# Reworked attention prologue: per-slice loads and projections, scans over four PSUM banks, and row splits and copies redistributed across engines

A Trainium2 kernel in raw Bass, reviewed for correctness before it was run.

## The reference

~~~python
import numpy as np
import jax
import jax.numpy as jnp
def _softmax(x, axis=-1):
    return jax.nn.softmax(x, axis=axis)
def _gelu(x):
    return jax.nn.gelu(x, approximate=True)
def _silu(x):
    return jax.nn.silu(x)
def _sigmoid(x):
    return jax.nn.sigmoid(x)
def _layernorm(x, axis=-1, eps=1e-5):
    m = jnp.mean(x, axis=axis, keepdims=True)
    v = jnp.var(x, axis=axis, keepdims=True)
    return (x - m) / jnp.sqrt(v + eps)
def _scatter_add(tgt, idx, src, axis=0):
    return tgt.at[idx].add(src)
def _segment_sum(src, seg, n):
    return jax.ops.segment_sum(src, seg, n)
kernel_name = 'mk_conv_seq_d2_conv_nchw256_7ca1c2'
def setup_inputs(seed: int = 0):
    np.random.seed(seed)
    _w = jnp.asarray
    def _rec_inputs():
        import jax
        import jax.numpy as jnp
        _gk = jax.random.key(seed)
        x = -0.0002928 + 1 * jax.random.normal(jax.random.fold_in(_gk, 1), (4, 256, 64, 64), jnp.float32)
        return x
    x = _rec_inputs()
    def _L0_conv_setup():
        import jax, jax.numpy as jnp
        import numpy as np
        key = jax.random.key(seed)
        k1, k2, k3 = jax.random.split(key, 3)
        B, C, H, W = (4, 256, 64, 64)
        K = max(C // 16, 8)
        x = jax.random.normal(k1, (B, C, H, W), dtype=jnp.float32)
        w1 = jax.random.normal(k2, (K, C), dtype=jnp.float32) * (1.0 / np.sqrt(C))
        b1 = jax.random.normal(k3, (K,), dtype=jnp.float32) * 0.01
        return {'x': x, 'w1': w1, 'b1': b1}
    _L0_conv_all = _L0_conv_setup()
    _L0_conv_in = {k: v for k, v in _L0_conv_all.items() if k in ('w1', 'b1', )}
    del _L0_conv_all
    def _L1_conv_setup():
        import jax, jax.numpy as jnp
        import numpy as np
        EPS = 1e-05
        def _binary_act(x):
            sgn = jnp.sign(x)
            ax = jnp.clip(x, -1.0, 1.0)
            out3 = jnp.where(ax < 0, ax * ax + 2.0 * ax, -ax * ax + 2.0 * ax)
            return jax.lax.stop_gradient(sgn - out3) + out3
        def _binarize_weights(w):
            alpha = jax.lax.stop_gradient(jnp.mean(jnp.abs(w), axis=(1, 2, 3), keepdims=True))
            cw = jnp.clip(w, -1.0, 1.0)
            return jax.lax.stop_gradient(alpha * jnp.sign(w) - cw) + cw
        def _block(x, weights, gamma, beta):
            a = _binary_act(x)
            bw = _binarize_weights(weights)
            y = jax.lax.conv_general_dilated(a, bw, window_strides=(1, 1), padding=((1, 1), (1, 1)), dimension_numbers=('NCHW', 'OIHW', 'NCHW'))
            mu = jnp.mean(y, axis=(0, 2, 3), keepdims=True)
            var = jnp.mean((y - mu) ** 2, axis=(0, 2, 3), keepdims=True)
            yhat = (y - mu) * jax.lax.rsqrt(var + EPS)
            out = yhat * gamma[None, :, None, None] + beta[None, :, None, None]
            return out + x
        key = jax.random.key(seed)
        k1, k2 = jax.random.split(key)
        N, C, H, W = (32, 256, 56, 56)
        x = jax.random.normal(k1, (N, C, H, W), dtype=jnp.float32)
        weights = jax.random.normal(k2, (C, C, 3, 3), dtype=jnp.float32) * 0.001
        gamma = jnp.ones((C,), dtype=jnp.float32)
        beta = jnp.zeros((C,), dtype=jnp.float32)
        return {'x': x, 'weights': weights, 'gamma': gamma, 'beta': beta}
    _L1_conv_all = _L1_conv_setup()
    _L1_conv_in = {k: v for k, v in _L1_conv_all.items() if k in ('weights', 'gamma', 'beta', )}
    del _L1_conv_all
    return {
        "x": x,
        "L0_conv_w1": _L0_conv_in["w1"],
        "L0_conv_b1": _L0_conv_in["b1"],
        "L1_conv_weights": _L1_conv_in["weights"],
        "L1_conv_gamma": _L1_conv_in["gamma"],
        "L1_conv_beta": _L1_conv_in["beta"],
    }
def reference(x, L0_conv_w1, L0_conv_b1, L1_conv_weights, L1_conv_gamma, L1_conv_beta):
    import jax
    import jax.numpy as jnp
    def _L0_conv_ref(x, w1, b1):
        import jax, jax.numpy as jnp
        import numpy as np
        B, C, H, W = x.shape
        N = H * W
        xf = x.reshape(B, C, N)
        f = jnp.einsum('kc,bcn->bkn', w1, xf) + b1[None, :, None]
        energy = jnp.einsum('bkn,bkm->bnm', f, f)
        attention = jax.nn.softmax(energy, axis=-1)
        out = jnp.einsum('bcm,bnm->bcn', xf, attention)
        out = out.reshape(B, C, H, W)
        return x + out * 0.1
    def _L1_conv_ref(x, weights, gamma, beta):
        import jax, jax.numpy as jnp
        import numpy as np
        EPS = 1e-05
        def _binary_act(x):
            sgn = jnp.sign(x)
            ax = jnp.clip(x, -1.0, 1.0)
            out3 = jnp.where(ax < 0, ax * ax + 2.0 * ax, -ax * ax + 2.0 * ax)
            return jax.lax.stop_gradient(sgn - out3) + out3
        def _binarize_weights(w):
            alpha = jax.lax.stop_gradient(jnp.mean(jnp.abs(w), axis=(1, 2, 3), keepdims=True))
            cw = jnp.clip(w, -1.0, 1.0)
            return jax.lax.stop_gradient(alpha * jnp.sign(w) - cw) + cw
        def _block(x, weights, gamma, beta):
            a = _binary_act(x)
            bw = _binarize_weights(weights)
            y = jax.lax.conv_general_dilated(a, bw, window_strides=(1, 1), padding=((1, 1), (1, 1)), dimension_numbers=('NCHW', 'OIHW', 'NCHW'))
            mu = jnp.mean(y, axis=(0, 2, 3), keepdims=True)
            var = jnp.mean((y - mu) ** 2, axis=(0, 2, 3), keepdims=True)
            yhat = (y - mu) * jax.lax.rsqrt(var + EPS)
            out = yhat * gamma[None, :, None, None] + beta[None, :, None, None]
            return out + x
        return _block(x, weights, gamma, beta)
    def _gn(v, G=32, eps=1e-5):
        B_, C_, H_, W_ = v.shape
        g = v.reshape(B_, G, C_ // G, H_, W_)
        m = jnp.mean(g, axis=(2, 3, 4), keepdims=True)
        s = jnp.var(g, axis=(2, 3, 4), keepdims=True)
        return ((g - m) / jnp.sqrt(s + eps)).reshape(v.shape)
    def _ln_c(v, eps=1e-6):
        m = jnp.mean(v, axis=1, keepdims=True)
        s = jnp.var(v, axis=1, keepdims=True)
        return (v - m) / jnp.sqrt(s + eps)
    def _ln_t(v, eps=1e-5):
        m = jnp.mean(v, axis=-1, keepdims=True)
        s = jnp.var(v, axis=-1, keepdims=True)
        return (v - m) / jnp.sqrt(s + eps)
    def _to_tokens(v):
        B_, C_, H_, W_ = v.shape
        return v.reshape(B_, C_, H_ * W_).transpose(0, 2, 1)
    def _from_tokens(t, like):
        B_, C_, H_, W_ = like.shape
        return t.transpose(0, 2, 1).reshape(B_, C_, H_, W_)
    x = _L0_conv_ref(x, L0_conv_w1, L0_conv_b1)
    x = _L1_conv_ref(x, L1_conv_weights, L1_conv_gamma, L1_conv_beta)
    return x
_drawn_inputs = setup_inputs
def setup_inputs(seed=0):
    import zlib
    import numpy as np
    out = dict(_drawn_inputs(seed))
    spreads = {'L1_conv_gamma': (1.0, 0.2), 'L1_conv_beta': (0.0, 0.1)}
    factors = {'L0_conv_b1': 3.862}
    for name, (base, spread) in spreads.items():
        noise = np.random.default_rng([zlib.crc32(name.encode()), seed]).standard_normal(out[name].shape)
        drawn = base * np.exp(spread * noise) if base else spread * noise
        out[name] = jnp.asarray(drawn.astype(out[name].dtype))
    for name, factor in factors.items():
        out[name] = (out[name] * factor).astype(out[name].dtype)
    return out
~~~

## The kernel before

This version passed the check below.

Parts that the change does not touch are left out, as marked.

~~~python
from contextlib import ExitStack
import numpy as np
import concourse.bass as bass
from concourse import mybir
F32 = mybir.dt.float32
F32R = mybir.dt.float32r
BF16 = mybir.dt.bfloat16
I16 = mybir.dt.int16
ALU = mybir.AluOpType
ACT = mybir.ActivationFunctionType
AX = mybir.AxisListType
ds = bass.ds
NB, C, H, W = 4, 256, 64, 64
N = H * W
CT = C // 128
KF = 16
SPLIT_A = (1, 1, 2, 2, 1, 3)
SPLIT_B = (1, 2, 1, 2, 3, 1)
KE = KF * len(SPLIT_A)
KS = KE + 3
MT = N // 128
QC = 256
QT = QC // 128
CH = N // QC
GM = 4
G = MT // GM
RP = 4
SC = 512
SCN = QT * N // SC
SL = N // 512
XQ = 4
PROJECT_AT = (2, 4)
WC = 4
DEN = 10.0
EPS = 1e-5
TAPS = 9
PW = W + 2
UR = 16
UN = H // UR
UP = UR // 2
VK = 4
VLEN = VK * CT * UP * PW
PADLEN = CT * (UR + 2) * PW
# ... lines 44 to 83 left out
def load_x2(sp, x2d, b, to, sems):
    view = x2d.rearrange("(t p n) -> t p n", p=128, n=CT * QC)
    per = CH // UN
    for k in range(UN):
        for c in range(CT):
            t0 = 1 + b * CH + k * per
            sp.dma_start(to[:, c, k * UR * W:(k + 1) * UR * W].rearrange("p (j n) -> p j n", n=QC),
                         view[t0:t0 + per, :, c * QC:(c + 1) * QC].rearrange("j p n -> p j n")
                         ).then_inc(sems[k], 16)
def sign_unit(nc, act, b, u, r, r_in, due, pads, signed):
    lo, hi = max(u * UR - 1, 0), min((u + 1) * UR + 1, H)
    for k in range(lo // UR, (hi - 1) // UR + 1):
        act.wait_ge(r_in[k], due)
    row = lo - (u * UR - 1)
    for c in range(CT):
# ... lines 99 to 101 left out
def transform_unit(nc, pad, v, v_done):
# ... lines 103 to 105 left out
    nc.gpsimd.tensor_tensor(v[:, 2], d[2], d[1], ALU.subtract)
    nc.gpsimd.tensor_tensor(v[:, 3], d[1], d[3], ALU.subtract).then_inc(v_done, 1)
def attention(nc, x, w1r, cols, ident, wn, wt, x2d, shared):
    xn, An, Bn, fw, tab, wk, al, sems = shared
# ... lines 110 to 113 left out
    V = [v_view(An), v_view(Bn)]
    sw = [xn[:, c, TAPS * C:TAPS * C * 3 // 2].bitcast(BF16).rearrange("p (t o) -> p t o", o=C) for c in range(CT)]
    with ExitStack() as ctx:
        def sb(name, shape, dt):
            return ctx.enter_context(nc.sbuf_tensor(name, shape, dt))
        def ps(name, shape, dt=F32):
            return ctx.enter_context(nc.psum_tensor(name, shape, dt))
        def sem(name):
            return ctx.enter_context(nc.semaphore(name))
        xh = sb("xh", [128, MT, C + 2], F32R)
        xl = sb("xl", [128, MT, C], F32R)
        A = sb("A", [128, N], BF16)
        Bq = sb("Bq", [128, N], BF16)
        P = sb("P", [128, 2, GM * QC], F32)
        Ph = sb("Ph", [128, RP, GM, QC], F32R)
        Pl = sb("Pl", [128, RP, GM, QC], F32R)
        w1s = sb("w1s", [128, CT, 128], F32)
        col = sb("col", [128, 8], F32)
        idf = sb("idf", [128, 128], F32)
        idb = sb("idb", [128, 128], BF16)
        pm = sb("pm", [128, SCN], F32)
        negm = sb("negm", [128, QT], F32)
        ms = sb("ms", [128, 3 * QT], BF16)
        mr = sb("mr", [128, 2, QT], F32)
        mrow = sb("mrow", [3 * QT, 128], BF16)
        rd = sb("rd", [128, QT], F32)
        xs = sb("xs", [128, QT, C], F32)
        x2t = sb("x2t", [128, QT, C], F32)
        x2s = sb("x2s", [128, CT, QC], F32)
        pe2 = [ps(f"pe2_{k}", [128, GM * QC]) for k in range(2)]
        acc = [ps(f"acc_{i}", [128, 512]) for i in range(QT)]
        misc = [ps(f"misc_{k}", [128, 512]) for k in range(2)]
        outer_done = sem("outer_done")
        inner_done = sem("inner_done")
        const_in = sem("const_in")
        idb_done = sem("idb_done")
        fill_done = sem("fill_done")
        x_in = [sem(f"x_in{k}") for k in range(XQ)]
        f_filled = sem("f_filled")
        f_copied = sem("f_copied")
        split_step = sem("split_step")
        ab_done = sem("ab_done")
        border_done = sem("border_done")
        scan_filled = sem("scan_filled")
        scan_reduced = sem("scan_reduced")
        neg_done = sem("neg_done")
        ms_step = sem("ms_step")
        ms_done = sem("ms_done")
        m_filled = sem("m_filled")
        m_copied = sem("m_copied")
        m_stored = sem("m_stored")
        xt_filled = sem("xt_filled")
        xh_done = sem("xh_done")
        xl_done = sem("xl_done")
# ... lines 168 to 180 left out
        def _(sp):
            sp.dma_start(w1s[:], w1r.rearrange("(t p) k -> p t k", p=128)).then_inc(const_in, 16)
            sp.dma_start(col[:], cols).then_inc(const_in, 16)
            sp.dma_start(idf[:], ident).then_inc(const_in, 16)
            def load_x(at):
                batch = x[ds(at, C * N)].rearrange("(t p n) -> p t n", p=128, n=N)
                for k in range(XQ):
                    sp.dma_start(xn[:, :, k * (N // XQ):(k + 1) * (N // XQ)],
                                 batch[:, :, k * (N // XQ):(k + 1) * (N // XQ)]).then_inc(x_in[k], 16)
            def store_shift(due, dst):
                sp.wait_ge(m_copied, due)
                sp.dma_start(dst, mrow[:, :]).then_inc(m_stored, 16)
            def store_x2(due, at):
                sp.wait_ge(back_copied, due)
                sp.dma_start(x2d[ds(at, C * QC)].rearrange("(p n) -> p n", p=128),
                             x2s[:, :, :].rearrange("p c n -> p (c n)")).then_inc(x2_stored, 16)
            load_x(0)
            store_shift(1, Bn[KE:KS, 0:QC].rearrange("k (i c) -> k i c", i=QT))
            def ahead(value):
                return value if isinstance(value, int) else sp.snap(value)
            def chunk(b, j, parts):
                t = b * CH + j
                shift_due, back_due, x2_at = ahead(t + 2), ahead(t + 1), ahead(t * (C * QC))
                if "border" in parts:
                    dst = Bn[KE:KS, 0:QC]
                else:
                    dst = Bq[KE:KS, ds(ahead((j + 1) * QC), QC)] if "last" not in parts else None
                if "spread" in parts:
                    spread_due, x_at = ahead((b + 1) * (MT // 2)), ahead((b + 1) * (C * N))
                store_x2(back_due, x2_at)
                if "last" not in parts:
                    store_shift(shift_due, dst.rearrange("k (i c) -> k i c", i=QT))
                if "spread" in parts:
                    sp.wait_ge(xt_filled, spread_due)
                    if isinstance(b, int):
                        for c in range(CT):
                            sp.dma_start(xn[:, c, 0:TAPS * C], wt[c]).then_inc(w_in, 16)
                    else:
                        load_x(x_at)
                if "weights" in parts:
                    sp.wait_ge(w_signed, CT)
                    for c in range(CT):
                        sp.dma_start(xn[:, c, 0:TAPS * C], wn[c]).then_inc(w_in, 16)
                if "alpha" in parts:
                    sp.wait_ge(al_done, CT)
                    sp.wait_ge(wk_done, 1)
                    load_x2(sp, x2d, 0, xn, r0_in)
            walk(sp, chunk)
            store_x2(NB * CH + 1, NB * CH * C * QC)
            sp.wait_ge(x2_stored, 16 * (NB * CH + 1) + 1)
        @block.tensor
        def _(pe):
            pe.wait_ge(const_in, 48)
            pe.wait_ge(idb_done, 1)
            held = {0: None, 1: None}
            def take(bank):
                if held[bank]:
                    pe.wait_ge(*held[bank])
            def project(s, sl, half, bank):
                take(bank)
                for c in range(CT):
                    mm = pe.matmul(misc[bank][:, 0:256], w1s[:, c, :], xn[:, c, ds(sl * 512 + half * 256, 256)],
                                   start=c == 0, stop=c == CT - 1)
                mm.then_inc(f_filled, 1)
                held[bank] = (f_copied, s * 2 + (half + 1))
            def scan(T, i, q0, bank, a, bq):
                take(bank)
                mc = i // QT
                pe.matmul(misc[bank][:], a[0:KE, ds(q0 + (i % QT) * 128, 128)],
                          bq[0:KE, mc * SC:(mc + 1) * SC], start=True, stop=True).then_inc(scan_filled, 1)
                held[bank] = (scan_reduced, T * SCN + i + 1)
            def shift(T, bank):
                pe.wait_ge(ms_done, T + 1)
                take(bank)
                pe.transpose(misc[bank][0:3 * QT, 0:64].bitcast(BF16), ms[:, :], idb[:, :]).then_inc(m_filled, 1)
                held[bank] = (m_copied, T + 1)
            def back(t, bank):
                pe.wait_ge(evac_done, t * 2 + 2)
                take(bank)
                for c in range(CT):
                    for i in range(QT):
                        mm = pe.transpose(misc[bank][:, c * QC + i * 128:c * QC + (i + 1) * 128],
                                          x2t[:, i, c * 128:(c + 1) * 128], idf[:, :])
                mm.then_inc(back_filled, 1)
                held[bank] = (back_copied, t + 1)
            def spread(b, k, bank):
                take(bank)
                for h in range(2):
                    for c in range(CT):
                        m = 2 * k + h
                        mm = pe.transpose(misc[bank][:, h * C + c * 128:h * C + (c + 1) * 128],
                                          xn[:, c, m * 128:(m + 1) * 128], idf[:, :])
                mm.then_inc(xt_filled, 1)
                held[bank] = (xl_done, b * (MT // 2) + k + 1)
            def energy(g, c0):
                for k in range(GM):
                    m = g * GM + k
                    mm = pe.matmul(pe2[g % 2][:, k * QC:(k + 1) * QC], A[0:KS, m * 128:(m + 1) * 128],
                                   Bq[0:KS, ds(c0, QC)], start=True, stop=True)
                mm.then_inc(e_done, 1)
            def attend(t, g, between):
                for i in range(QT):
                    for k in range(GM):
# ... lines 284 to 288 left out
                        m = g * GM + k
                        first, last = g == 0 and k == 0, g == G - 1 and k == GM - 1
                        ph = Ph[:, g % RP, k, i * 128:(i + 1) * 128]
                        pl = Pl[:, g % RP, k, i * 128:(i + 1) * 128]
                        pe.matmul(acc[i][:, 0:C + 2], ph, xh[:, m, :], start=first, stop=False)
                        pe.matmul(acc[i][:, 0:C], ph, xl[:, m, :], start=False, stop=False)
                        mm = pe.matmul(acc[i][:, 0:C + 2], pl, xh[:, m, :], start=False, stop=last)
                        if last and i < QT - 1:
                            mm.then_inc(acc_done, 1)
                        if k == GM - 1 and i == QT - 1:
                            mm.then_inc(av_done, 1)
            pe.wait_ge(fill_done, 1)
            for s in range(SL + 1):
                if s < SL:
                    if s % (SL // XQ) == 0:
                        pe.wait_ge(x_in[s // (SL // XQ)], 16)
                    for half in range(2):
                        project(s, s, half, half)
                if s > 0:
                    pe.wait_ge(ab_done, 4 * s + 1)
                    for i in range(QT):
                        scan(0, (s - 1) * QT + i, 0, i % 2, An, Bn)
            shift(0, 0)
            for i in range(SCN):
                scan(1, i, QC, (i + 1) % 2, An, Bn)
            spread(0, 0, 0)
            pe.wait_ge(border_done, 2)
            energy(0, 0)
            spread(0, 1, 1)
            energy(1, 0)
            def chunk(b, j, parts):
                t = b * CH + j
                items = items_of(parts)
                if "last" in parts:
                    held[0], held[1] = (back_copied, t), (m_copied, t + 1)
                elif "spread" in parts:
                    for k in range(2):
                        held[k] = (xl_done, b * (MT // 2) + (k + 1))
                else:
                    for k in range(2):
                        held[k] = (scan_reduced, (t + 1) * SCN + (SCN - 1 + k))
                for g in range(G):
                    if "last" not in parts or g < G - 2:
                        pe.wait_ge(ph_done, t * G + (g + 1))
                        if g < G - 2:
                            energy(g + 2, j * QC)
                        else:
                            if g == G - 2:
                                pe.wait_ge(m_stored, (t + 2) * 16)
                            if "border" in parts and g == G - 2:
                                pe.wait_ge(border_done, (b + 2) * 2)
                            energy(g + 2 - G, 0 if "border" in parts else (j + 1) * QC)
                    def between(slot):
                        for at, kind, k, bank in items[g]:
                            if at != slot:
                                continue
                            if kind == "xt" and "border" in parts:
                                for q in range(XQ):
                                    pe.wait_ge(x_in[q], (b + 2) * 16)
                                spread(b + 1, k, bank)
                            elif kind == "xt":
# ... lines 350 to 354 left out
                            elif kind == "project":
                                for q in range(XQ if k == 0 else 0):
                                    pe.wait_ge(x_in[q], (b + 2) * 16)
                                project((b + 1) * SL + (j - 3), j - 3, k, bank)
                            elif "scan_next" in parts:
# ... lines 360 to 369 left out
        def _(act):
            def exps(q, g):
                act.wait_ge(e_done, q + 1)
                if not (isinstance(q, int) and q < 2):
                    act.wait_ge(pl_done, q - 1)
                nc.scalar.activation(P[:, g % 2, :], pe2[g % 2][:], ACT.Exp)
                if not (isinstance(q, int) and q < 2):
                    act.wait_ge(av_done, q - 1)
                nc.scalar.activation(Ph[:, g % RP, :, :].rearrange("p k n -> p (k n)"), pe2[g % 2][:],
                                     ACT.Exp).then_inc(ph_done, 1)
            def project(s, half, bank):
                n = slice(half * 256, (half + 1) * 256)
                act.wait_ge(f_filled, s * 2 + (half + 1))
                if not (isinstance(s, int) and s == 0):
                    act.wait_ge(ab_done, s * 4 + (2 * half - 1))
                nc.scalar.activation(Fp[0:KS, n], misc[bank][0:KS, 0:256], ACT.Identity, bias=col[0:KS, 0:1])
                nc.scalar.activation(f1[0:KS, n], misc[bank][0:KS, 0:256], ACT.Identity,
                                     bias=col[0:KS, 0:1]).then_inc(f_copied, 1)
            def spread(b, k, bank, seen):
                act.wait_ge(xt_filled, b * (MT // 2) + k + 1)
                act.wait_ge(xs_done, seen + 1)
                nc.scalar.copy(xh[:, 2 * k:2 * k + 2, 0:C],
                               misc[bank][:].rearrange("p (m c) -> p m c", m=2)).then_inc(xh_done, 1)
            def back(t, bank):
                act.wait_ge(back_filled, t + 1)
                act.wait_ge(x2_stored, t * 16 + 1)
                nc.scalar.copy(x2s[:, :, :].rearrange("p c n -> p (c n)"), misc[bank][:]).then_inc(back_copied, 1)
            act.wait_ge(const_in, 48)
            for s in range(SL):
                for half in range(2):
                    project(s, half, half)
            for k in range(2):
                spread(0, k, k, 0)
                exps(k, k)
            def chunk(b, j, parts):
                t = b * CH + j
                items = items_of(parts)
                for g in range(G):
                    if "last" not in parts or g < G - 2:
                        exps(t * G + (g + 2), (g + 2) % G)
                    for _, kind, k, bank in items[g]:
                        if kind == "xt" and "border" in parts:
                            spread(b + 1, k, bank, b * CH + 2)
                        elif kind == "xt":
                            spread(b, 2 * (g + 1) + k, bank, b * CH)
                        elif kind == "back":
                            back(t, bank)
                        elif kind == "project":
                            project((b + 1) * SL + (j - 3), k, bank)
                    if "weights" in parts and g in (2, 4):
                        act.wait_ge(w_in, 16 * CT)
                        c = g // 4
                        nc.scalar.activation(sw[c].rearrange("p t o -> p (t o)"), xn[:, c, 0:TAPS * C],
                                             ACT.Sign).then_inc(w_signed, 1)
                    if "last" in parts and g >= G - 2:
                        act.wait_ge(pad_zero, 2)
                        sign_unit(nc, act, 0, g - (G - 2), xn, r0_in, 32, pads, signed)
            walk(act, chunk)
            back(NB * CH, 0)
        @block.vector
        def _(dve):
            dve.wait_ge(const_in, 48)
            nc.vector.memset(x2t[:], 0.0).then_inc(evac_done, 2)
            nc.vector.memset(f2[:], 0.0).then_inc(ab_done, 1)
            nc.vector.tensor_copy(idb[:], idf[:]).then_inc(idb_done, 1)
            def split_parts(s, half):
                n = slice(half * 256, (half + 1) * 256)
                dve.wait_ge(f_copied, s * 2 + (half + 1))
                dve.wait_ge(ab_done, s * 4 + (2 * half + 1))
                nc.vector.scalar_tensor_tensor(f2[0:KS, n], f1[0:KS, n], -1.0, Fp[0:KS, n],
                                               ALU.mult, ALU.add).then_inc(split_step, 1)
                nc.vector.scalar_tensor_tensor(ta[0:KS, n], f1[0:KS, n], col[0:KS, 1:2], Fp[0:KS, n],
                                               ALU.mult, ALU.add).then_inc(split_step, 1)
                nc.vector.scalar_tensor_tensor(tb[0:KS, n], f1[0:KS, n], col[0:KS, 3:4], Fp[0:KS, n],
                                               ALU.mult, ALU.add).then_inc(split_step, 1)
            def split_rows(s, sl, half):
                n = slice(half * 256, (half + 1) * 256)
                dve.wait_ge(split_step, s * 6 + (3 * half + 3))
                nc.vector.scalar_tensor_tensor(An[0:KS, ds(sl * 512 + half * 256, 256)], f2[0:KS, n],
                                               col[0:KS, 2:3], ta[0:KS, n], ALU.mult, ALU.add).then_inc(ab_done, 1)
                nc.vector.scalar_tensor_tensor(Bn[0:KS, ds(sl * 512 + half * 256, 256)], f2[0:KS, n],
                                               col[0:KS, 4:5], tb[0:KS, n], ALU.mult, ALU.add).then_inc(ab_done, 1)
            def scan(T, i, bank):
                dve.wait_ge(scan_filled, T * SCN + (i + 1))
                nc.vector.tensor_reduce(pm[:, i:i + 1], misc[bank][:], AX.X, ALU.max).then_inc(scan_reduced, 1)
                if i == SCN - 1:
                    dve.wait_ge(scan_reduced, T * SCN + SCN)
                    dve.wait_ge(ms_done, T)
                    nc.vector.tensor_reduce(negm[:], pm[:].rearrange("p (k i) -> p i k", i=QT), AX.X, ALU.max,
                                            negate=True).then_inc(neg_done, 1)
            def shift(T, bank):
                dve.wait_ge(m_filled, T + 1)
                dve.wait_ge(m_stored, T * 16)
                nc.vector.tensor_copy(mrow[:, :], misc[bank][0:3 * QT, 0:64].bitcast(BF16)).then_inc(m_copied, 1)
            def border(b, t):
                dve.wait_ge(ab_done, (b + 1) * (4 * SL) + 1)
                dve.wait_ge(m_stored, (t + 1) * 16)
                nc.vector.tensor_copy(A[0:KS, :], An[0:KS, 0:N]).then_inc(border_done, 1)
                nc.vector.tensor_copy(Bq[0:KS, :], Bn[0:KS, 0:N]).then_inc(border_done, 1)
            def spread(b, k, bank):
                dve.wait_ge(xh_done, b * (MT // 2) + k + 1)
                nc.vector.tensor_tensor(xl[:, 2 * k:2 * k + 2, :], misc[bank][:].rearrange("p (m c) -> p m c", m=2),
                                        xh[:, 2 * k:2 * k + 2, 0:C].bitcast(F32), ALU.subtract).then_inc(xl_done, 1)
            def lower(q, g):
                dve.wait_ge(ph_done, q + 1)
                nc.vector.tensor_tensor(Pl[:, g % RP, :, :].rearrange("p k n -> p (k n)"), P[:, g % 2, :],
                                        Ph[:, g % RP, :, :].rearrange("p k n -> p (k n)").bitcast(F32),
                                        ALU.subtract).then_inc(pl_done, 1)
            def evacuate(t, i):
                if i < QT - 1:
                    dve.wait_ge(acc_done, t + 1)
                else:
                    dve.wait_ge(av_done, t * G + (G + 2))
                nc.vector.reciprocal(rd[:, i:i + 1], acc[i][:, C:C + 1]).then_inc(rd_done, 1)
                dve.wait_ge(rd_done, t * 2 + (i + 1))
                dve.wait_ge(xs_done, t + 2)
                dve.wait_ge(back_filled, t + 1)
                nc.vector.scalar_tensor_tensor(x2t[:, i, :], acc[i][:, 0:C], rd[:, i:i + 1], xs[:, i, :],
                                               ALU.mult, ALU.add).then_inc(evac_done, 1)
            def make_weights():
                dve.wait_ge(w_signed, CT)
                for c in range(CT):
                    rows = [sw[c][:, 3 * k:3 * k + 3, :] for k in range(3)]
                    nc.vector.tensor_copy(wk[:, c, 0, :, :], rows[0])
                    nc.vector.tensor_copy(wk[:, c, 3, :, :], rows[2])
                    nc.vector.tensor_tensor(wk[:, c, 1, :, :], rows[0], rows[2], ALU.add).then_inc(outer_done, 1)
                    dve.wait_ge(outer_done, c + 1)
                    nc.vector.tensor_tensor(wk[:, c, 2, :, :], wk[:, c, 1, :, :], rows[1],
                                            ALU.subtract).then_inc(inner_done, 1)
                    dve.wait_ge(inner_done, c + 1)
                    last = nc.vector.tensor_tensor(wk[:, c, 1, :, :], wk[:, c, 1, :, :], rows[1], ALU.add)
                last.then_inc(wk_done, 1)
            for s in range(SL):
                for half in range(2):
                    split_parts(s, half)
                    split_rows(s, s, half)
                for i in range(QT):
                    scan(0, s * QT + i, i % 2)
            shift(0, 0)
            for i in range(SCN):
                scan(1, i, (i + 1) % 2)
            border(0, 0)
            for k in range(2):
                spread(0, k, k)
            lower(0, 0)
            def chunk(b, j, parts):
                t = b * CH + j
                items = items_of(parts)
                for g in range(G):
                    for _, kind, k, bank in items[g]:
                        if kind == "scan":
                            scan(t + 2, 2 * g + k, bank)
                    if "last" not in parts or g < G - 1:
                        lower(t * G + (g + 1), (g + 1) % G)
                    for _, kind, k, bank in items[g]:
                        if kind == "xt" and "border" in parts:
                            spread(b + 1, k, bank)
                        elif kind == "xt":
                            spread(b, 2 * (g + 1) + k, bank)
# ... lines 529 to 549 left out
        def _(pool):
            nc.gpsimd.memset(xh[:, :, C:C + 2].bitcast(F32), DEN).then_inc(fill_done, 1)
            pool.wait_ge(fill_done, 1)
            nc.gpsimd.memset(mr[:], 0.0).then_inc(av_done, 2)
            nc.gpsimd.memset(xs[:], 0.0).then_inc(xs_done, 1)
            nc.gpsimd.memset(x2s[:], 0.0).then_inc(x2_stored, 1)
            pool.wait_ge(av_done, 2)
            def parts_of_max(T):
                pool.wait_ge(neg_done, T + 1)
                pool.wait_ge(m_filled, T)
                nc.gpsimd.tensor_tensor(ms[:, 0:QT], negm[:], mr[:, 1, :], ALU.add).then_inc(ms_step, 1)
                pool.wait_ge(ms_step, T * 3 + 1)
                nc.gpsimd.tensor_tensor(mr[:, 0, :], negm[:], ms[:, 0:QT], ALU.subtract).then_inc(ms_step, 1)
                pool.wait_ge(ms_step, T * 3 + 2)
                nc.gpsimd.tensor_tensor(ms[:, QT:2 * QT], mr[:, 0, :], mr[:, 1, :], ALU.add).then_inc(ms_step, 1)
                pool.wait_ge(ms_step, T * 3 + 3)
                nc.gpsimd.tensor_tensor(ms[:, 2 * QT:3 * QT], mr[:, 0, :], ms[:, QT:2 * QT],
                                        ALU.subtract).then_inc(ms_done, 1)
            parts_of_max(0)
            def chunk(b, j, parts):
                t = b * CH + j
                if "last" not in parts:
                    parts_of_max(t + 1)
                pool.wait_ge(evac_done, t * 2 + 2)
                if "spread" in parts:
                    pool.wait_ge(xl_done, b * (MT // 2) + 2)
                else:
                    pool.wait_ge(xl_done, (b + 1) * (MT // 2))
                nc.gpsimd.tensor_tensor(xs[:], xh[:, ds(j * QT, QT), 0:C].bitcast(F32),
                                        xl[:, ds(j * QT, QT), :].bitcast(F32), ALU.add).then_inc(xs_done, 1)
                if "last" in parts:
                    for k in range(2):
                        nc.gpsimd.memset((fw, tab)[k][:], 0.0).then_inc(pad_zero, 1)
                    for u in range(2):
                        pool.wait_ge(signed, CT * (u + 1))
                        transform_unit(nc, pads[u], V[u], v_done)
            walk(pool, chunk)
def convolution(nc, gb, x2d, out, shared):
    SLOT = (0, 1, 2, 0)
    LAST = (1, 2, 3, 0)
    PIECE = UR * W
# ... lines 591 to 593 left out
    V = [v_view(An), v_view(Bn)]
    z = [t[:, 0:2 * PIECE].bitcast(F32) for t in (An, Bn)]
    with ExitStack() as ctx:
        def sb(name, shape, dt):
            return ctx.enter_context(nc.sbuf_tensor(name, shape, dt))
        def sem(name):
            return ctx.enter_context(nc.semaphore(name))
        xr = [xn, sb("xr1", [128, CT, N], F32), sb("xr2", [128, CT, N], F32)]
        Y = sb("Y", [128, CT, NB * N], I16)
# ... lines 603 to 610 left out
        pm = [[ctx.enter_context(nc.psum_tensor(f"pm{o}_{k}", [128, UP * W], F32)) for k in range(VK)]
# ... lines 612 to 629 left out
        SM = (lambda k: sm[:, k, :])
        ORDER = (1, 2, 0, 3)
# ... lines 632 to 651 left out
        @block.gpsimd
        def _(pool):
            nc.gpsimd.memset(plus[:], 0.0).then_inc(y_done, 2)
            nc.gpsimd.memset(none[:], 0.0).then_inc(none_done, 1)
            pool.wait_ge(none_done, 1)
            def unit(U, u, edges):
                pool.wait_ge(m_filled, (U - 1) * (VK * CT))
                if u == 0:
                    nc.gpsimd.tensor_tensor(pads[0][:, :, 0:1, :], none[:], none[:], ALU.add).then_inc(edge_done, 1)
                    pool.wait_ge(edge_done, edges)
                if u == UN - 1:
                    nc.gpsimd.tensor_tensor(pads[1][:, :, UR + 1:UR + 2, :], none[:], none[:],
                                            ALU.add).then_inc(edge_done, 1)
                    pool.wait_ge(edge_done, edges)
                pool.wait_ge(signed, U * CT + CT)
                transform_unit(nc, pads[u % 2], V[u % 2], v_done)
            unit(2, 2, 0)
# ... lines 669 to 672 left out
        @block.scalar
        def _(act):
            for U in range(NB * UN):
                if U + 2 < NB * UN:
                    b, u = divmod(U + 2, UN)
                    act.wait_ge(v_done, U + 1)
                    sign_unit(nc, act, b, u, xr[SLOT[b]], r_in[SLOT[b]], 64 if b == 3 else 32, pads, signed)
                for o in range(CT):
                    n = U * CT + o
                    act.wait_ge(m_filled, VK * n + 1)
                    nc.scalar.copy(m1[:, o, :], pm[o][1][:]).then_inc(m1_done, 1)
            act.wait_ge(root_in, 1)
            nc.scalar.activation(SM(3), SM(2), ACT.Sqrt).then_inc(root_done, 1)
            act.wait_ge(coef_done, 2)
            act.wait_ge(m_filled, NB * UN * CT * VK)
            n = 0
            for b in LAST:
                for c in range(CT):
                    for k in range(UN):
                        if n >= 2:
                            act.wait_ge(r_done, n - 1)
                        nc.scalar.activation(z[n % 2], Y[:, c, b * N + k * PIECE:b * N + (k + 1) * PIECE],
                                             ACT.Identity, scale=sm[:, 7, c:c + 1],
                                             bias=sm[:, 9, c:c + 1]).then_inc(z_done, 1)
                        n += 1
        @block.tensor
        def _(pe):
            pe.wait_ge(wk_done, 1)
            with pe.Fori(0, NB * UN // 2) as h:
                for u in range(2):
                    pe.wait_ge(v_done, h * 2 + (u + 1))
                    for o in range(CT):
                        pe.wait_ge(y_done, h * (2 * CT) + (u * CT + o + 1))
                        for k in ORDER:
                            for c in range(CT):
                                for dx in range(3):
                                    mm = pe.matmul(pm[o][k][:], wk[:, c, k, dx, o * 128:(o + 1) * 128],
                                                   V[u][:, k, c, :, dx:dx + W],
                                                   start=c == 0 and dx == 0, stop=c == CT - 1 and dx == 2)
                            mm.then_inc(m_filled, 1)
        @block.vector
        def _(dve):
            with dve.Fori(0, NB * UN // 2) as h:
                for u in range(2):
                    for o in range(CT):
# ... lines 718 to 720 left out
                        dve.wait_ge(m1_done, h * (2 * CT) + (n + 1))
                        dve.wait_ge(m_filled, h * (2 * CT * VK) + (n * VK + 2))
                        nc.vector.tensor_tensor(plus[:], pm[o][2][:], m1[:, o, :], ALU.add).then_inc(half_done, 1)
                        nc.vector.tensor_tensor(minus[:], m1[:, o, :], pm[o][2][:],
                                                ALU.subtract).then_inc(half_done, 1)
                        dve.wait_ge(half_done, h * (4 * CT) + (2 * n + 2))
                        dve.wait_ge(m_filled, h * (2 * CT * VK) + (n * VK + 3))
                        nc.vector.scalar_tensor_tensor(
                            rows[:, :, 0, :], plus[:].rearrange("p (r w) -> p r w", w=W), 0.5,
                            pm[o][0][:].rearrange("p (r w) -> p r w", w=W), ALU.mult, ALU.add)
                        dve.wait_ge(m_filled, h * (2 * CT * VK) + (n * VK + 4))
                        nc.vector.scalar_tensor_tensor(
                            rows[:, :, 1, :], minus[:].rearrange("p (r w) -> p r w", w=W), 0.5,
# ... lines 734 to 752 left out
            then(nc.vector.tensor_tensor(SM(10), SM(1), SM(0), ALU.mult))
            nc.vector.tensor_scalar(SM(2), SM(10), EPS, None, ALU.add).then_inc(root_in, 1)
            dve.wait_ge(root_done, 1)
            then(nc.vector.reciprocal(SM(4), SM(3)))
            then(nc.vector.tensor_tensor(SM(5), SM(4), SM(0), ALU.mult))
            then(nc.vector.tensor_tensor(SM(7), SM(5), g2[:, 0:2], ALU.mult))
            then(nc.vector.tensor_tensor(SM(8), SM(7), mv[:, :, 0], ALU.mult))
            nc.vector.tensor_tensor(SM(9), g2[:, 2:4], SM(8), ALU.subtract).then_inc(coef_done, 2)
            n = 0
            for b in LAST:
                slot = SLOT[b] if b else 1
                for c in range(CT):
                    for k in range(UN):
# ... lines 766 to 768 left out
                        r = xr[slot][:, c, k * PIECE:(k + 1) * PIECE]
                        nc.vector.tensor_tensor(r, z[(n - 1) % 2], r, ALU.add).then_inc(r_done, 1)
def build(nc, x, w1r, cols, ident, wn, wt, gb, x2d, out):
    with ExitStack() as ctx:
        def sb(name, shape, dt):
            return ctx.enter_context(nc.sbuf_tensor(name, shape, dt))
        def sem(name):
            return ctx.enter_context(nc.semaphore(name))
# ... lines 777 to 788 left out
def kernel(x, L0_conv_w1, L0_conv_b1, L1_conv_weights, L1_conv_gamma, L1_conv_beta):
# ... lines 790 to 812 left out
    args = [nc.dram_tensor(n, a.shape, F32, kind="ExternalInput").ap() for n, a in arrays.items()]
    args.append(nc.dram_tensor("x2", ((NB * CH + 1) * C * QC,), F32, kind="Internal").ap())
    args.append(nc.dram_tensor("out", (NB, C, N), F32, kind="ExternalOutput").ap())
# ... lines 816 to 818 left out
~~~

## The change

The change shortens the start of the attention phase, before the steady chunk loop. Batch 0 arrives in eight 512-column loads, each projected whole into `pe2`. The f2 split moves to GpSimd and the A/Bq copies to ScalarE. The maximum scans rotate over the idle `misc` and `acc` banks, and the first shift transpose uses `pe2[1]`. Scans of the second query tile then overlap the first shift, the spreads and the first energy matmuls, and a dummy Exp loads the table early.

~~~diff
--- before.py
+++ after.py
@@ -27,9 +27,9 @@
 RP = 4
 SC = 512
 SCN = QT * N // SC
 SL = N // 512
-XQ = 4
+XQ = SL
 PROJECT_AT = (2, 4)
 WC = 4
 DEN = 10.0
 EPS = 1e-5
@@ -136,14 +136,17 @@
         ms = sb("ms", [128, 3 * QT], BF16)
         mr = sb("mr", [128, 2, QT], F32)
         mrow = sb("mrow", [3 * QT, 128], BF16)
         rd = sb("rd", [128, QT], F32)
+        warm = sb("warm", [128, 1], F32)
         xs = sb("xs", [128, QT, C], F32)
         x2t = sb("x2t", [128, QT, C], F32)
         x2s = sb("x2s", [128, CT, QC], F32)
         pe2 = [ps(f"pe2_{k}", [128, GM * QC]) for k in range(2)]
         acc = [ps(f"acc_{i}", [128, 512]) for i in range(QT)]
         misc = [ps(f"misc_{k}", [128, 512]) for k in range(2)]
+        banks = misc + acc + [pe2[1]]
+        SHIFT0 = 4
         outer_done = sem("outer_done")
         inner_done = sem("inner_done")
         const_in = sem("const_in")
         idb_done = sem("idb_done")
@@ -151,8 +154,10 @@
         x_in = [sem(f"x_in{k}") for k in range(XQ)]
         f_filled = sem("f_filled")
         f_copied = sem("f_copied")
         split_step = sem("split_step")
+        first_f2 = sem("first_f2")
+        warm_done = sem("warm_done")
         ab_done = sem("ab_done")
         border_done = sem("border_done")
         scan_filled = sem("scan_filled")
         scan_reduced = sem("scan_reduced")
@@ -194,9 +199,10 @@
                 sp.wait_ge(back_copied, due)
                 sp.dma_start(x2d[ds(at, C * QC)].rearrange("(p n) -> p n", p=128),
                              x2s[:, :, :].rearrange("p c n -> p (c n)")).then_inc(x2_stored, 16)
             load_x(0)
-            store_shift(1, Bn[KE:KS, 0:QC].rearrange("k (i c) -> k i c", i=QT))
+            sp.wait_ge(border_done, 2)
+            store_shift(1, Bq[KE:KS, 0:QC].rearrange("k (i c) -> k i c", i=QT))
             def ahead(value):
                 return value if isinstance(value, int) else sp.snap(value)
             def chunk(b, j, parts):
                 t = b * CH + j
@@ -231,9 +237,9 @@
         @block.tensor
         def _(pe):
             pe.wait_ge(const_in, 48)
             pe.wait_ge(idb_done, 1)
-            held = {0: None, 1: None}
+            held = {k: None for k in range(5)}
             def take(bank):
                 if held[bank]:
                     pe.wait_ge(*held[bank])
             def project(s, sl, half, bank):
@@ -245,15 +251,15 @@
                 held[bank] = (f_copied, s * 2 + (half + 1))
             def scan(T, i, q0, bank, a, bq):
                 take(bank)
                 mc = i // QT
-                pe.matmul(misc[bank][:], a[0:KE, ds(q0 + (i % QT) * 128, 128)],
+                pe.matmul(banks[bank][:, 0:SC], a[0:KE, ds(q0 + (i % QT) * 128, 128)],
                           bq[0:KE, mc * SC:(mc + 1) * SC], start=True, stop=True).then_inc(scan_filled, 1)
                 held[bank] = (scan_reduced, T * SCN + i + 1)
             def shift(T, bank):
                 pe.wait_ge(ms_done, T + 1)
                 take(bank)
-                pe.transpose(misc[bank][0:3 * QT, 0:64].bitcast(BF16), ms[:, :], idb[:, :]).then_inc(m_filled, 1)
+                pe.transpose(banks[bank][0:3 * QT, 0:64].bitcast(BF16), ms[:, :], idb[:, :]).then_inc(m_filled, 1)
                 held[bank] = (m_copied, T + 1)
             def back(t, bank):
                 pe.wait_ge(evac_done, t * 2 + 2)
                 take(bank)
@@ -299,23 +305,30 @@
                             mm.then_inc(av_done, 1)
             pe.wait_ge(fill_done, 1)
             for s in range(SL + 1):
                 if s < SL:
-                    if s % (SL // XQ) == 0:
-                        pe.wait_ge(x_in[s // (SL // XQ)], 16)
-                    for half in range(2):
-                        project(s, s, half, half)
+                    pe.wait_ge(x_in[s], 16)
+                    if s >= 2:
+                        pe.wait_ge(f_copied, 2 * (s - 1))
+                    for c in range(CT):
+                        mm = pe.matmul(pe2[s % 2][:, 0:512], w1s[:, c, :], xn[:, c, s * 512:(s + 1) * 512],
+                                       start=c == 0, stop=c == CT - 1)
+                    mm.then_inc(f_filled, 2)
                 if s > 0:
                     pe.wait_ge(ab_done, 4 * s + 1)
-                    for i in range(QT):
-                        scan(0, (s - 1) * QT + i, 0, i % 2, An, Bn)
-            shift(0, 0)
+                    for i in range((s - 1) * QT, s * QT):
+                        scan(0, i, 0, i % 4, An, Bn)
+            for k in range(2):
+                spread(0, k, k)
             for i in range(SCN):
-                scan(1, i, QC, (i + 1) % 2, An, Bn)
-            spread(0, 0, 0)
-            pe.wait_ge(border_done, 2)
-            energy(0, 0)
-            spread(0, 1, 1)
+                if i == 2:
+                    pe.wait_ge(f_copied, 2 * SL)
+                    shift(0, SHIFT0)
+                scan(1, i, QC, 2 + i % 2, An, Bn)
+                if i == SCN // 2 + 1:
+                    pe.wait_ge(border_done, 2)
+                    pe.wait_ge(m_stored, 16)
+                    energy(0, 0)
             energy(1, 0)
             def chunk(b, j, parts):
                 t = b * CH + j
                 items = items_of(parts)
@@ -394,13 +407,30 @@
                 act.wait_ge(back_filled, t + 1)
                 act.wait_ge(x2_stored, t * 16 + 1)
                 nc.scalar.copy(x2s[:, :, :].rearrange("p c n -> p (c n)"), misc[bank][:]).then_inc(back_copied, 1)
             act.wait_ge(const_in, 48)
-            for s in range(SL):
-                for half in range(2):
-                    project(s, half, half)
+            nc.scalar.activation(warm[:], col[:, 0:1], ACT.Exp).then_inc(warm_done, 1)
+            for s in range(SL + 1):
+                if s < SL:
+                    act.wait_ge(f_filled, 2 * s + 2)
+                    if s > 0:
+                        act.wait_ge(split_step, 6 * s)
+                        act.wait_ge(first_f2, s)
+                    bank = pe2[s % 2][0:KS, 0:512]
+                    nc.scalar.activation(Fp[0:KS, :], bank, ACT.Identity, bias=col[0:KS, 0:1])
+                    nc.scalar.activation(f1[0:KS, :], bank, ACT.Identity, bias=col[0:KS, 0:1]).then_inc(f_copied, 2)
+                if s > 0:
+                    n = slice((s - 1) * 512, s * 512)
+                    act.wait_ge(ab_done, 4 * s + 1)
+                    last = nc.scalar.copy(A[0:KS, n], An[0:KS, n])
+                    if s == SL:
+                        last.then_inc(border_done, 1)
+                    last = nc.scalar.copy(Bq[0:KS, n], Bn[0:KS, n])
+                    if s == SL:
+                        last.then_inc(border_done, 1)
             for k in range(2):
                 spread(0, k, k, 0)
+            for k in range(2):
                 exps(k, k)
             def chunk(b, j, parts):
                 t = b * CH + j
                 items = items_of(parts)
@@ -450,18 +480,18 @@
                 nc.vector.scalar_tensor_tensor(Bn[0:KS, ds(sl * 512 + half * 256, 256)], f2[0:KS, n],
                                                col[0:KS, 4:5], tb[0:KS, n], ALU.mult, ALU.add).then_inc(ab_done, 1)
             def scan(T, i, bank):
                 dve.wait_ge(scan_filled, T * SCN + (i + 1))
-                nc.vector.tensor_reduce(pm[:, i:i + 1], misc[bank][:], AX.X, ALU.max).then_inc(scan_reduced, 1)
+                nc.vector.tensor_reduce(pm[:, i:i + 1], banks[bank][:, 0:SC], AX.X, ALU.max).then_inc(scan_reduced, 1)
                 if i == SCN - 1:
                     dve.wait_ge(scan_reduced, T * SCN + SCN)
                     dve.wait_ge(ms_done, T)
                     nc.vector.tensor_reduce(negm[:], pm[:].rearrange("p (k i) -> p i k", i=QT), AX.X, ALU.max,
                                             negate=True).then_inc(neg_done, 1)
             def shift(T, bank):
                 dve.wait_ge(m_filled, T + 1)
                 dve.wait_ge(m_stored, T * 16)
-                nc.vector.tensor_copy(mrow[:, :], misc[bank][0:3 * QT, 0:64].bitcast(BF16)).then_inc(m_copied, 1)
+                nc.vector.tensor_copy(mrow[:, :], banks[bank][0:3 * QT, 0:64].bitcast(BF16)).then_inc(m_copied, 1)
             def border(b, t):
                 dve.wait_ge(ab_done, (b + 1) * (4 * SL) + 1)
                 dve.wait_ge(m_stored, (t + 1) * 16)
                 nc.vector.tensor_copy(A[0:KS, :], An[0:KS, 0:N]).then_inc(border_done, 1)
@@ -499,19 +529,33 @@
                     dve.wait_ge(inner_done, c + 1)
                     last = nc.vector.tensor_tensor(wk[:, c, 1, :, :], wk[:, c, 1, :, :], rows[1], ALU.add)
                 last.then_inc(wk_done, 1)
             for s in range(SL):
-                for half in range(2):
-                    split_parts(s, half)
-                    split_rows(s, s, half)
-                for i in range(QT):
-                    scan(0, s * QT + i, i % 2)
-            shift(0, 0)
+                dve.wait_ge(f_copied, 2 * s + 2)
+                if s > 0:
+                    dve.wait_ge(ab_done, 4 * s + 1)
+                nc.vector.scalar_tensor_tensor(ta[0:KS, :], f1[0:KS, :], col[0:KS, 1:2], Fp[0:KS, :],
+                                               ALU.mult, ALU.add).then_inc(split_step, 3)
+                nc.vector.scalar_tensor_tensor(tb[0:KS, :], f1[0:KS, :], col[0:KS, 3:4], Fp[0:KS, :],
+                                               ALU.mult, ALU.add).then_inc(split_step, 3)
+                dve.wait_ge(first_f2, s + 1)
+                dve.wait_ge(split_step, 6 * s + 6)
+                n = slice(s * 512, (s + 1) * 512)
+                nc.vector.scalar_tensor_tensor(An[0:KS, n], f2[0:KS, :], col[0:KS, 2:3],
+                                               ta[0:KS, :], ALU.mult, ALU.add).then_inc(ab_done, 2)
+                nc.vector.scalar_tensor_tensor(Bn[0:KS, n], f2[0:KS, :], col[0:KS, 4:5],
+                                               tb[0:KS, :], ALU.mult, ALU.add).then_inc(ab_done, 2)
+                if s > 0:
+                    for i in range((s - 1) * QT, s * QT):
+                        scan(0, i, i % 4)
+            for i in range((SL - 1) * QT, SL * QT):
+                scan(0, i, i % 4)
             for i in range(SCN):
-                scan(1, i, (i + 1) % 2)
-            border(0, 0)
-            for k in range(2):
-                spread(0, k, k)
+                if i == 2:
+                    shift(0, SHIFT0)
+                    for k in range(2):
+                        spread(0, k, k)
+                scan(1, i, 2 + i % 2)
             lower(0, 0)
             def chunk(b, j, parts):
                 t = b * CH + j
                 items = items_of(parts)
@@ -564,8 +608,12 @@
                 nc.gpsimd.tensor_tensor(ms[:, QT:2 * QT], mr[:, 0, :], mr[:, 1, :], ALU.add).then_inc(ms_step, 1)
                 pool.wait_ge(ms_step, T * 3 + 3)
                 nc.gpsimd.tensor_tensor(ms[:, 2 * QT:3 * QT], mr[:, 0, :], ms[:, QT:2 * QT],
                                         ALU.subtract).then_inc(ms_done, 1)
+            for s in range(SL):
+                pool.wait_ge(f_copied, 2 * s + 2)
+                pool.wait_ge(ab_done, 4 * s + 1)
+                nc.gpsimd.tensor_tensor(f2[0:KS, :], Fp[0:KS, :], f1[0:KS, :], ALU.subtract).then_inc(first_f2, 1)
             parts_of_max(0)
             def chunk(b, j, parts):
                 t = b * CH + j
                 if "last" not in parts:
~~~

## The check

The check is the build for the chip, then a run in the instruction-level simulator with its race detector on. The run must end, and the outputs must be finite and agree with the reference within bounds. The ways it can end:

A. it passes
B. a data race: two accesses to the same memory (SBUF, PSUM or DRAM) that nothing orders, a PSUM bank conflict among them
C. a semaphore race: a wait that different increments can meet, or an increment or clear that is not ordered with a wait and can change what the wait sees
D. deadlock or hang: instructions wait on each other for ever, whether the build finds the cycle, the simulator stops, or the run times out
E. NaN or inf turns up in an output or on the way
F. wrong values: finite, but they differ from the reference by more than the check allows
G. a read of memory that was never written or still holds another tile's data, or an access out of bounds
H. the build refuses the kernel: no space, an operand or instruction that the hardware rules do not allow, or a check of the builder such as low-precision accumulation
I. the chip stops the program with an error

## The review, before the run

Constants: SL=8, SCN=16, QT=2, KE=96, KS=99, XQ now 8.

**Projection through pe2.** PE writes `pe2[s % 2][:, 0:512]`, one full bank. It first waits `f_copied >= 2*(s-1)`, so ACT has read slice s-2. `f_filled` and `f_copied` end at 16, and the loop's `s*2 + (half+1)` continues at 17. Safe.

**Fp, f1, f2, ta, tb.**
- ACT overwrites Fp/f1 after `split_step >= 6*s` (DVE read them) and `first_f2 >= s` (Pool read them).
- Pool overwrites f2 after `ab_done >= 4*s+1`.
- DVE overwrites ta/tb after its own `ab_done >= 4*s+1`, and reads f2 after `first_f2 >= s+1`.
- The totals `split_step` 48 and `ab_done` 33 match the loop's formulas for s=8.
- The f2 arithmetic is unchanged: an fp32 subtract written to f2.

**A and Bq.** ACT copies slice s-1 after `ab_done >= 4*s+1`, and its last two copies raise `border_done` to 2. SP waits for that before storing the shift into `Bq[KE:KS, 0:QC]`. PE waits for both `border_done` 2 and `m_stored` 16 before `energy(0, 0)`. DVE's later border increments follow an `m_stored` wait that descends from SP's wait, so the mixed producers are ordered.

**PSUM.**
- T=0 scans use banks `i % 4` on both engines. T=1 uses `2 + i % 2`. `held` gives each bank its previous reader.
- Spreads on misc 0 and 1 wait for `scan_reduced` 13 and 14.
- The shift into `pe2[1]` waits for `f_copied` 16. `energy(1, 0)` follows `m_stored` 16, which follows DVE's copy out of that bank.
- The first attend into `acc` needs Pl, and `lower(0, 0)` follows scan(1,15) on DVE. The matmuls shown have no wait between ph and pl, so the Pl wait must precede the first `acc` write.

**Deadlock.** PE's shift at i=2 needs `ms_done` 1, which needs `negm`, which needs only T=0 scans. DVE's shift and spreads need PE's shift and ACT's spreads, which PE feeds before its T=1 scans. At i=9 PE waits for SP, which waits for DVE's shift at i=2. No cycle.

**Space and operands.** One `[128, 1]` tile and six semaphores are added. The 512-column fp32 matmul fits a bank. GpSimd touches SBUF only.

**Least trusted: `pm` across the T=0/T=1 boundary on DVE.** At i=15 of T=0, `nc.vector.tensor_reduce(negm[:], pm[:].rearrange(...))` reads all 16 columns and raises `neg_done`. The next DVE instruction is `scan(1, 0, 2)`, which writes `pm[:, 0:1]`. Its only wait is `scan_filled >= 17`.

PE reaches 17 after `take(2)`, which is `scan_reduced >= 15`, and after the spreads' 13 and 14. None of these depends on `negm`. `scan(1, 1, 3)` writes `pm[:, 1:2]` after `scan_filled` 18, which needs only `scan_reduced` 16, also raised before `negm`. The first wait that descends from `neg_done` is `m_filled >= 1` in `shift(0, SHIFT0)`, now placed at i=2, after both writes.

The old prologue ran `shift(0, 0)` before any T=1 scan, so the chain neg_done, ms_done, m_filled closed this hazard. In the chunk loop, `evacuate` makes DVE wait on its own later `rd_done`, and it appears to fall between the last scan of one chunk and the first of the next.

So a write-after-read on one deep-pipelined engine is left to program order. The rest of this kernel never relies on that where visible: `inner_done` exists only to order a DVE write after a DVE read, and the ta/tb wait on `ab_done` is the same kind. Values would still come out right in an in-order run, so the race detector is what would object. If it accepts same-engine program order for write-after-read, everything else holds.

Chances: A 39%, B 51%, C 2%, D 2%, E 1%, F 2%, G 1%, H 2%, I 0%.

Forecast: B

## The result

The version failed with a data race.

~~~text
RaceCondition: Single-core race (core 0)
WRITE(pm) without proper synchronization with prior op READ(pm) which is DVE instruction #52, but this WRITE is only synchronized with DVE instructions through #51.
Prior Instruction I-5908 : DVE TensorReduce wait:S[ms_done]>=0 out=[dt.float32@negm_set:[[2, 128], [1, 2]]] in=[dt.float32@pm_set:[[16, 128], [1, 2], [2, 8]]] op=AluOpType.max axis=AxisListType.X negate=True  update:S[neg_done]++1
Current Instruction I-5910 : DVE TensorReduce wait:S[scan_filled]>=17 out=[dt.float32@pm_set:[[16, 128], [1, 1]]] in=[dt.float32@acc_0_set:[[512, 128], [1, 512]]] op=AluOpType.max axis=AxisListType.X  update:S[scan_reduced]++1
~~~

## The repair

A later version passed the same check. Against the failing version:

~~~diff
--- before.py
+++ after.py
@@ -475,18 +475,20 @@
             def split_rows(s, sl, half):
                 n = slice(half * 256, (half + 1) * 256)
                 dve.wait_ge(split_step, s * 6 + (3 * half + 3))
                 nc.vector.scalar_tensor_tensor(An[0:KS, ds(sl * 512 + half * 256, 256)], f2[0:KS, n],
                                                col[0:KS, 2:3], ta[0:KS, n], ALU.mult, ALU.add).then_inc(ab_done, 1)
                 nc.vector.scalar_tensor_tensor(Bn[0:KS, ds(sl * 512 + half * 256, 256)], f2[0:KS, n],
                                                col[0:KS, 4:5], tb[0:KS, n], ALU.mult, ALU.add).then_inc(ab_done, 1)
             def scan(T, i, bank):
                 dve.wait_ge(scan_filled, T * SCN + (i + 1))
+                if i == 0 and not (isinstance(T, int) and T == 0):
+                    dve.wait_ge(neg_done, T)
                 nc.vector.tensor_reduce(pm[:, i:i + 1], banks[bank][:, 0:SC], AX.X, ALU.max).then_inc(scan_reduced, 1)
                 if i == SCN - 1:
                     dve.wait_ge(scan_reduced, T * SCN + SCN)
                     dve.wait_ge(ms_done, T)
                     nc.vector.tensor_reduce(negm[:], pm[:].rearrange("p (k i) -> p i k", i=QT), AX.X, ALU.max,
                                             negate=True).then_inc(neg_done, 1)
             def shift(T, bank):
                 dve.wait_ge(m_filled, T + 1)
                 dve.wait_ge(m_stored, T * 16)
~~~

## Why

The race is on `pm`, the `[128, SCN]` tile that holds one partial maximum per scan. `scan(T, i, bank)` writes `pm[:, i:i + 1]`. At `i == SCN - 1` it also issues the reduction `nc.vector.tensor_reduce(negm[:], pm[:].rearrange("p (k i) -> p i k", i=QT), ...)`, which reads all 16 columns and raises `neg_done`. The next round of scans overwrites the same columns.

**Order on VectorE after the change.** The T=0 round ends with `scan(0, 15, 3)` and the `negm` reduction. The next loop starts at once with `scan(1, 0, 2)`, because `shift(0, SHIFT0)` now sits under `if i == 2:`. The write to `pm[:, 0:1]` has one wait, `scan_filled >= 1 * 16 + 1 = 17`. The message shows that wait, and it names `acc_0`, which is `banks[2]`.

**What that wait proves.** TensorE raises `scan_filled` to 17 in `scan(1, 0, QC, 2, An, Bn)`.
- `take(2)` waits for the previous user of bank 2, the scan with i=14, so `scan_reduced >= 15`.
- The two spreads before it wait for 13 and 14, from i=12 and i=13.
- TensorE's own wait for `ms_done` 1 lies in its `shift(0, SHIFT0)`, at i=2, later in code order.

The first two do not descend from `neg_done`, and the third comes after the matmul that raises `scan_filled` to 17.

**The numbers in the message.** Before the reduction VectorE issues 3 setup instructions (two memsets and the `idb` copy), 4 x 8 = 32 split instructions and 16 scans, 51 in all. The reduction is therefore #52. VectorE's own `dve.wait_ge(scan_reduced, T * SCN + SCN)` covers everything through the last scan, #51. Nothing covers #52, which is what the checker says.

**Why the earlier version passed.** There VectorE ran `shift(0, 0)` before any T=1 scan. That function waits `m_filled >= 1`, which follows the transpose, which follows `ms_done` 1, which follows `neg_done` 1. The wait was there for the transpose's result, and it also protected `pm`. Moving the shift into the T=1 loop at i=2 left two writes, i=0 and i=1, ahead of that protection. The run reports only the first. The second waits for `scan_filled` 18, for which `take(3)` adds only `scan_reduced >= 16`, so it was uncovered too.

**The repair.** It adds one guarded wait and nothing else:
`if i == 0 and not (isinstance(T, int) and T == 0):`
`dve.wait_ge(neg_done, T)`

For T=1 it waits for `neg_done` 1, which the T=0 reduction raises. The write at i=0 then follows the completed read, and the later columns follow it on the same engine. This is a real ordering, so it cures the race and does not merely quiet the checker. It cannot deadlock by itself: the reduction stands earlier in VectorE's own code and does not depend on any T=1 scan. The guard leaves out T=0, which has no earlier round. The move of the shift is kept, so the overlap with the T=1 scans stays, apart from this one wait.

**Not settled.** The same wait also runs for T=2 and above in the chunk loop. The evidence does not show whether any of those rounds needed it: `items_of`, which places the scans, is left out, and the failing run stopped at T=1. The other new parts (`pe2` projections, GpSimd's `f2`, ScalarE's copies into `A` and `Bq`) are untouched by the repair, and the later version passed with them.

## On a chip

No run on a chip is shown, and harm looks unlikely: the Trainium skill ("VectorE: DVE Perf Modes") gives `tensor_reduce` 1x mode only, so by inference the later instruction must stream 512 PSUM columns before it writes its single column, while the earlier one has 16 values to read. The stale results measured on that page are for a same-engine read after a write, not for this write after a read, so safety is an inference and not something the page grants.

## The review in hindsight

The review was right, and the deciding step was to ask what a wait proves: "Its only wait is `scan_filled >= 17`", followed by tracing `take(2)` back to `scan_reduced >= 15` and finding that nothing there descends from `neg_done`. Comparing with the old prologue, where `shift(0, 0)` closed the chain, showed why a passing kernel could lose the ordering.

Two small gaps remain. It left 39% on a pass, resting on whether the checker accepts program order. The kernel's own `dve.wait_ge(scan_reduced, T * SCN + SCN)`, a VectorE wait on VectorE's own scans, would not have settled that: it orders a read after writes. The `inner_done` wait that the review cited is the write-after-read case, and it pointed the right way.

It also covered later rounds with "`evacuate` makes DVE wait on its own later `rd_done`", which speaks of chunk to chunk. The step from T=1 to T=2 in the new prologue has only `lower(0, 0)` visible between the reduction and the first chunk, and the review did not examine it separately. Nothing shown says that this step raced.

## What to carry to other kernels

When a change moves a step with a wait later, list every buffer that this wait protected, including buffers the step never touches. For a tile reused every round, trace the first write of a round back through its waits and check that at least one of them descends from the last read of the round before, even when both are on one engine. This checker did not accept program order on VectorE for a write after a read. Here, with the read and all the writes in one engine's queue, a wait on the reader's own completion semaphore at the first write was a small repair that kept the moved shift.
